# A change to a kernel

A Trainium2 kernel in Tile for eight cores. Each change is traced through the code before it is run; then its result is given, and at the end why.

## The inputs

From the reference program:

~~~python
kernel_name = 'mk_xattn_ffn_d1_seqx_r8_776fa1'
_drawn_inputs = setup_float32
def setup_float32(seed: int=0):
    np.random.seed(seed)
    _w = jnp.asarray
    def _rec_inputs():
        import jax
        import jax.numpy as jnp
        _rk = jax.random.key(0)
        x = 7.22e-05 + 1 * jax.random.normal(jax.random.fold_in(_rk, 1), (16, 128, 256), jnp.float32)
        _lenS = 128 - jax.random.randint(jax.random.fold_in(_rk, 7), (16,), 0, max(1, 128 // 4) + 1, jnp.int32)
        _lenS2 = 128 - jax.random.randint(jax.random.fold_in(_rk, 8), (16,), 0, max(1, 128 // 4) + 1, jnp.int32)
        _ctx_512P = jax.random.normal(jax.random.fold_in(_rk, 11), (16, 16, 64), jnp.float32)
        _ctx_512c = jax.random.dirichlet(jax.random.fold_in(_rk, 511), 0.3 * jnp.ones((16,), jnp.float32), (16, 128))
        _ctx_512t = jnp.einsum('bsk,bkd->bsd', _ctx_512c, _ctx_512P)
        _ctx_512t = _ctx_512t * jax.lax.rsqrt(jnp.mean(jnp.square(_ctx_512t)) + 1e-12) * 0.953939
        ctx_512 = -0.000514642 + 1.00011 * (_ctx_512t + 0.3 * jax.random.normal(jax.random.fold_in(_rk, 611), (16, 128, 64), jnp.float32))
        return (x, ctx_512)
    x, ctx_512 = _rec_inputs()
    def _L0_xattn_setup():
        import jax, jax.numpy as jnp
        import numpy as np
        import math
        NUM_Q_HEADS = 32
        NUM_KV_HEADS = 8
        key = jax.random.key(0)
        k1, k2, k3 = jax.random.split(key, 3)
        B, S, E = (2, 256, 256)
        kv_E = NUM_KV_HEADS * (E // NUM_Q_HEADS)
        q = jax.random.normal(k1, (B, S, E), dtype=jnp.float32)
        k = jax.random.normal(k2, (B, S, kv_E), dtype=jnp.float32)
        v = jax.random.normal(k3, (B, S, kv_E), dtype=jnp.float32)
        return {'q': q, 'k': k, 'v': v}
    _L0_xattn_all = _L0_xattn_setup()
    _L0_xattn_in = {k: v for k, v in _L0_xattn_all.items() if k in ()}
    del _L0_xattn_all
    def _L0_ffn_setup():
        import jax, jax.numpy as jnp
        import numpy as np
        NUM_ACT = 2
        key = jax.random.key(0)
        k1, k2, k3, k4, k5 = jax.random.split(key, 5)
        B, S, D, I, E = (4, 64, 256, 512, 8)
        x = jax.random.normal(k1, (B, S, D), dtype=jnp.float32)
        gate_w = jax.random.normal(k2, (E, D), dtype=jnp.float32) * 0.02
        w1 = jax.random.normal(k3, (E, I, D), dtype=jnp.float32) * 0.02
        w2 = jax.random.normal(k4, (E, D, I), dtype=jnp.float32) * 0.02
        w3 = jax.random.normal(k5, (E, I, D), dtype=jnp.float32) * 0.02
        return {'x': x, 'gate_w': gate_w, 'w1': w1, 'w2': w2, 'w3': w3}
    _L0_ffn_all = _L0_ffn_setup()
    _L0_ffn_in = {k: v for k, v in _L0_ffn_all.items() if k in ('gate_w', 'w1', 'w2', 'w3')}
    del _L0_ffn_all
    return {'x': x, 'ctx_512': ctx_512, 'L0_ffn_gate_w': _L0_ffn_in['gate_w'], 'L0_ffn_w1': _L0_ffn_in['w1'], 'L0_ffn_w2': _L0_ffn_in['w2'], 'L0_ffn_w3': _L0_ffn_in['w3']}
def setup_float32(seed=0):
    import zlib
    import numpy as np
    out = dict(_drawn_inputs(seed))
    spreads = {}
    factors = {'L0_ffn_gate_w': 5.254, 'L0_ffn_w1': 4.615, 'L0_ffn_w2': 4.568, 'L0_ffn_w3': 4.567}
    for name, (base, spread) in spreads.items():
        noise = np.random.default_rng([zlib.crc32(name.encode()), seed]).standard_normal(out[name].shape)
        drawn = base * np.exp(spread * noise) if base else spread * noise
        out[name] = jnp.asarray(drawn.astype(out[name].dtype))
    for name, factor in factors.items():
        out[name] = (out[name] * factor).astype(out[name].dtype)
    return out
def setup_inputs():
    return {k: jnp.asarray(v).astype(jnp.bfloat16) for k, v in setup_float32(0).items()}
~~~

## The kernel

This version passes the check below.

~~~python
from contextlib import ExitStack
import numpy as np
import ml_dtypes
from concourse import bass, mybir
from concourse.kernels.custom_comms.operand import get_peer_info
from concourse.libnrt import ArmIdentity
AF = mybir.ActivationFunctionType
OP = mybir.AluOpType
AX = mybir.AxisListType
F32 = mybir.dt.float32
F16 = mybir.dt.float16
I32 = mybir.dt.int32
BF = mybir.dt.bfloat16
PSUM = bass.MemoryType.PSUM
R8 = ("core_a", "core_b", "hbm")
SCALE = float(1.0 / np.sqrt(8.0))
K2MAX = 198.0
def input_shard_spec():
    return {
        "x": (R8, None, None),
        "ctx_512": (R8, None, None),
        "L0_ffn_w1": (R8, None, None),
        "L0_ffn_w2": (R8, None, None),
        "L0_ffn_w3": (R8, None, None),
    }
def slow_path(tc, S):
    nc = tc.nc
    V, A, T, G = nc.vector, nc.scalar, nc.tensor, nc.gpsimd
    xs, cs, idf, gT, wall = S["xs"], S["cs"], S["idf"], S["gT"], S["wall"]
    with tc.tile_pool(name="sl", bufs=1) as sl, tc.tile_pool(name="sps", bufs=1, space=PSUM) as sp:
        q = sl.tile([128, 2, 256], F32, name="sq")
        kf = sl.tile([128, 2, 64], F32, name="skf")
        o = sl.tile([128, 2, 256], F32, name="so")
        mv = sl.tile([128, 2, 2], F32, name="smv")
        st = sl.tile([128, 6], F32, name="sst")
        r = sl.tile([128, 2], F32, name="sr")
        x1 = sl.tile([128, 2, 256], F32, name="sx1")
        xT = sl.tile([128, 2, 2, 128], BF, name="sxT")
        xT32 = sl.tile([128, 2, 2, 128], F32, name="sxT32")
        gt = sl.tile([128, 2, 8], F32, name="sgt")
        def ln(dst, src):
            for b in range(2):
                V.bn_stats(st[:], src[:, b, :])
                V.bn_aggr(mv[:, b, :], st[:])
            V.tensor_scalar(r[:], mv[:, :, 1], 1e-5, None, OP.add)
            for b in range(2):
                G.tensor_tensor(r[:, b:b + 1], r[:, b:b + 1], S["mh"], OP.pow)
            for b in range(2):
                V.tensor_scalar(dst[:, b, :], src[:, b, :], mv[:, b, 0:1], r[:, b:b + 1], OP.subtract, OP.mult)
        ln(q, xs)
        V.tensor_copy(kf[:], cs[:])
        qt = sl.tile([8, 5, 128], F32, name="sqt")
        mx = sl.tile([128, 4], F32, name="smx")
        pe = sl.tile([128, 4, 128], F32, name="spe")
        pt = sl.tile([128, 4, 128], F32, name="spt")
        sm = sl.tile([128, 4], F32, name="ssm")
        xk = sl.tile([128, 40], F32, name="sxk")
        ov = sl.tile([128, 32], F32, name="sov")
        ps5 = sp.tile([8, 4, 128], F32, name="sps5")
        ps6 = sp.tile([8, 128], F32, name="sps6")
        pss = sp.tile([128, 4, 128], F32, name="spss")
        pso = sp.tile([128, 4, 8], F32, name="spso")
        for b in range(2):
            with tc.For_i(0, 8, 1) as kh:
                V.tensor_copy(xk[:, 0:32], q[:, b, bass.ds(kh * 32, 32)])
                V.tensor_copy(xk[:, 32:40], kf[:, b, bass.ds(kh * 8, 8)])
                for g in range(4):
                    T.transpose(ps5[:, g, :], xk[:, g * 8:g * 8 + 8], idf)
                T.transpose(ps6[:], xk[:, 32:40], idf)
                V.tensor_copy(qt[:, 0:4, :], ps5[:])
                V.tensor_copy(qt[:, 4, :], ps6[:])
                for g in range(4):
                    T.matmul(pss[:, g, :], qt[:, g, :], qt[:, 4, :], start=True, stop=True)
                V.reduce_max(mx[:], pss[:], axis=AX.X)
                V.tensor_tensor(pe[:], pss[:], mx[:].unsqueeze(2).to_broadcast([128, 4, 128]), OP.subtract)
                A.activation(pe[:], pe[:], AF.Exp, scale=SCALE)
                V.reduce_sum(sm[:], pe[:], axis=AX.X)
                V.reciprocal(sm[:], sm[:])
                for g in range(4):
                    T.transpose(pss[:, g, :], pe[:, g, :], idf)
                V.tensor_copy(pt[:], pss[:])
                for g in range(4):
                    T.matmul(pso[:, g, :], pt[:, g, :], xk[:, 32:40], start=True, stop=True)
                V.tensor_tensor(ov[:].rearrange("p (g d) -> p g d", d=8), pso[:],
                                sm[:].unsqueeze(2).to_broadcast([128, 4, 8]), OP.mult)
                V.tensor_copy(o[:, b, bass.ds(kh * 32, 32)], ov[:])
        V.tensor_tensor(x1[:], o[:], xs[:], OP.add)
        ln(q, x1)
        tp = sp.tile([128, 2, 128], F32, name="stp")
        lg = sp.tile([128, 8], F32, name="slg")
        m8 = sl.tile([128, 8], F32, name="sm8")
        ex = sl.tile([128, 8], F32, name="sex")
        dn = sl.tile([128, 1], F32, name="sdn")
        for b in range(2):
            for k in range(2):
                T.transpose(tp[:, k, :], q[:, b, k * 128:(k + 1) * 128], idf)
            V.tensor_copy(xT32[:, :, b, :], tp[:])
            V.tensor_copy(xT[:, :, b, :], tp[:])
            for k in range(2):
                T.matmul(lg[:], xT32[:, k, b, :], gT[:, k, :], start=(k == 0), stop=(k == 1))
            V.max(m8[:], lg[:])
            V.tensor_scalar(ex[:], lg[:], m8[:, 0:1], None, OP.subtract)
            A.activation(ex[:], ex[:], AF.Exp)
            V.scalar_tensor_tensor(gt[:, b, :], lg[:], m8[:, 1:2], ex[:], OP.is_ge, OP.mult)
            V.reduce_sum(dn[:], gt[:, b, :], axis=AX.X)
            V.reciprocal(dn[:], dn[:])
            V.tensor_scalar(gt[:, b, :], gt[:, b, :], dn[:], None, OP.mult)
        we = sl.tile([128, 4, 768], BF, name="swe")
        ge = sl.tile([128, 2], F32, name="sge")
        s1 = sl.tile([128, 256], BF, name="ss1")
        hT = sl.tile([128, 4, 256], BF, name="shT")
        h13 = sp.tile([128, 2, 256], F32, name="sh13")
        yp = sp.tile([128, 2, 256], F32, name="syp")
        with tc.For_i(0, 8, 1) as e:
            for c in range(4):
                V.tensor_copy(we[:, c, :], wall[c][:, bass.ds(e, 1), :].rearrange("p o f -> p (o f)"))
            V.tensor_copy(ge[:], gt[:, :, bass.ds(e, 1)].rearrange("p b o -> p (b o)"))
            for c in range(4):
                for j in range(2):
                    for k in range(2):
                        T.matmul(h13[:, j, :], we[:, c, (j * 2 + k) * 128:(j * 2 + k + 1) * 128],
                                 xT[:, k].rearrange("p b t -> p (b t)"), start=(k == 0), stop=(k == 1))
                A.activation(s1[:], h13[:, 0, :], AF.Silu)
                V.tensor_tensor(hT[:, c, :], h13[:, 1, :], s1[:], OP.mult)
            for b in range(2):
                for c in range(4):
                    T.matmul(yp[:, b, :], hT[:, c, b * 128:(b + 1) * 128], we[:, c, 512:768], start=(c == 0), stop=(c == 3))
                V.scalar_tensor_tensor(x1[:, b, :], yp[:, b, :], ge[:, b:b + 1], x1[:, b, :], OP.mult, OP.add)
        for b in range(2):
            V.tensor_copy(S["ob"][b][:], x1[:, b, :])
def kernel(tc, ins, outs):
    nc = tc.nc
    x, ctx, gate = ins["x"], ins["ctx_512"], ins["L0_ffn_gate_w"]
    w1, w2, w3 = ins["L0_ffn_w1"], ins["L0_ffn_w2"], ins["L0_ffn_w3"]
    out = outs[0]
    V, A, T, G = nc.vector, nc.scalar, nc.tensor, nc.gpsimd
    ET = mybir.EngineType
    arms = [ArmIdentity(k, n=512) for k in range(512)]
    eye = np.eye(128, dtype=np.float32)
    up = np.triu(np.ones((128, 128), np.float32))
    one = np.ones((128, 128), np.float32)
    iot = np.tile(np.arange(1, 129, dtype=np.float32)[None], (128, 1))
    gm = np.zeros((128, 4), np.float32)
    for p in range(128):
        gm[p, (p // 8) % 4] = 1.0
    ca_d = nc.inline_tensor(eye.astype(np.float16), name="c_a")
    cs_d = nc.inline_tensor(np.concatenate([gm, np.full((128, 1), -0.5, np.float32), np.full((128, 1), np.e, np.float32), eye[:, 0:8]], 1).copy(), name="c_s")
    cb_d = nc.inline_tensor(np.concatenate([eye, up, one, iot], 1).astype(ml_dtypes.bfloat16), name="c_b")
    cf_d = nc.inline_tensor(eye.copy(), name="c_f")
    with tc.tile_pool(name="sb", bufs=1) as sb, tc.tile_pool(name="wk", bufs=2) as wk:
        cs = sb.tile([128, 2, 64], BF, name="cs")
        xs = sb.tile([128, 2, 256], BF, name="xs")
        cm4 = sb.tile([128, 14], F32, name="cm4")
        idh = sb.tile([128, 128], F16, name="idh")
        gw = sb.tile([8, 256], BF, name="gw")
        w1n = sb.tile([128, 4, 256], BF, name="w1n")
        w3n = sb.tile([128, 4, 256], BF, name="w3n")
        w2n = sb.tile([128, 2, 512], BF, name="w2n")
        cb = sb.tile([128, 512], BF, name="cb")
        cf = sb.tile([128, 128], F32, name="cf")
        nc.sync.dma_start(out=xs[:], in_=x.rearrange("b p d -> p b d"))
        nc.scalar.dma_start(out=cs[:], in_=ctx.rearrange("b p d -> p b d"))
        nc.sync.dma_start(out=idh[:], in_=ca_d[:])
        nc.scalar.dma_start(out=cm4[:], in_=cs_d[:])
        nc.sync.dma_start(out=cb[:], in_=cb_d[:])
        nc.sync.dma_start(out=w1n[:], in_=w1.rearrange("e (c p) d -> p (e c) d", p=128))
        nc.sync.dma_start(out=w3n[:], in_=w3.rearrange("e (c p) d -> p (e c) d", p=128))
        nc.sync.dma_start(out=w2n[:], in_=w2.rearrange("e (c p) i -> p (e c) i", p=128))
        nc.sync.dma_start(out=gw[:], in_=gate[:, :])
        nc.sync.dma_start(out=cf[:], in_=cf_d[:])
        idb, upt, ones, iota = cb[:, 0:128], cb[:, 128:256], cb[:, 256:384], cb[:, 384:512]
        mhe = sb.tile([128, 2], F32, name="mhe")
        idf, mh, ebase, id8 = cf[:], mhe[:, 0:1], mhe[:, 1:2], cm4[0:8, 6:14]
        G.memset(mhe[:, 0:1], -0.5)
        G.memset(mhe[:, 1:2], float(np.e))
        wmine = [sb.tile([128, 768], BF, name=f"wmine{c}") for c in range(4)]
        wall = [sb.tile([128, 8, 768], BF, name=f"wall{c}") for c in range(4)]
        qT = [sb.tile([128, 2, 128], F16, name=f"qT{b}") for b in range(2)]
        kpad = [[sb.tile([128, 4, 128], F16, name=f"kpad{b}{h}") for h in range(2)] for b in range(2)]
        va = sb.tile([128, 2, 8, 9], BF, name="va")
        gT = sb.tile([128, 2, 8], F32, name="gT")
        x1 = sb.tile([128, 2, 256], F32, name="x1")
        xn = [sb.tile([128, 256], BF, name=f"xn{b}") for b in range(2)]
        mk = [sb.tile([128, 8], BF, name=f"mk{b}") for b in range(2)]
        gb = [sb.tile([128, 8], BF, name=f"gb{b}") for b in range(2)]
        P = [sb.tile([128, 8, 128], BF, name=f"P{b}") for b in range(2)]
        ST = [sb.tile([128, 8, 128], BF, name=f"ST{b}") for b in range(2)]
        xg = [sb.tile([128, 2, 256], BF, name=f"xg{h}") for h in range(4)]
        PG = [sb.tile([128, 8, 128], BF, name=f"PG{b}") for b in range(2)]
        ob = [sb.tile([128, 256], BF, name=f"ob{b}") for b in range(2)]
        flag = sb.tile([128, 1], F32, name="flag")
        flags = sb.tile([128, 8, 1], F32, name="flags")
        redo = sb.tile([1, 1], I32, name="redo")
        cnti = sb.tile([1, 9], I32, name="cnti")
        warm = sb.tile([128, 512], BF, name="warm")
        lgh = [sb.tile([128, 8], F32, name=f"lgh{b}") for b in range(2)]
        m8 = [sb.tile([128, 8], F32, name=f"m8{b}") for b in range(2)]
        r2 = [sb.tile([128, 1], F32, name=f"r2{b}") for b in range(2)]
        mv2 = [sb.tile([128, 2], F32, name=f"mv2{b}") for b in range(2)]
        st2 = [sb.tile([128, 2, 6], F32, name=f"st2{b}") for b in range(2)]
        kmx = sb.tile([1, 1], F32, name="kmx")
        V.memset(warm[:], 0.0)
        G.memset(va[:], 1.0)
        G.memset(flag[:], 0.0)
        G.memset(cnti[:], 1)
        ged = sb.tile([128, 2], F32, name="ged")
        gdd = sb.tile([128, 2], F32, name="gdd")
        def gates_a(b):
            G.tensor_scalar(gdd[:, b:b + 1], m8[b][:, 1:2], m8[b][:, 0:1], r2[b][:], OP.subtract, OP.mult)
        def gates_p():
            G.tensor_tensor(ged[:], ebase.to_broadcast([128, 2]), gdd[:], OP.pow)
        def gates_b():
            u, w, g1, g2, gd = [wk.tile([128, 2], F32, name=f"gg{i}") for i in range(5)]
            t = [wk.tile([128, 8], F32, name="gt") for b in range(2)]
            return [
                lambda: [V.tensor_scalar(u[:], ged[:], 1.0, None, OP.add), V.tensor_scalar(w[:], ged[:], -1.0, 1.0, OP.mult, OP.add)],
                lambda: V.reciprocal(g1[:], u[:]),
                lambda: [V.tensor_tensor(g2[:], ged[:], g1[:], OP.mult), V.tensor_tensor(gd[:], w[:], g1[:], OP.mult)],
                lambda: [V.tensor_scalar(t[b][:], lgh[b][:], m8[b][:, 0:1], gd[:, b:b + 1], OP.is_ge, OP.mult) for b in range(2)],
                lambda: [V.scalar_tensor_tensor(gb[b][:], mk[b][:], g2[:, b:b + 1], t[b][:], OP.mult, OP.add) for b in range(2)],
            ]
        with tc.tile_pool(name="ps_tr", bufs=1, space=PSUM) as ptr, \
             tc.tile_pool(name="ps_av", bufs=2, space=PSUM) as pav, \
             tc.manual_schedule(engines={ET.PE, ET.Activation, ET.DVE, ET.Pool}):
            cst = ExitStack()
            cc = cst.enter_context(tc.collective(replica_groups=[list(range(8))], shared_outs=[w[:] for w in wall], sems=4))
            sct = ExitStack()
            psc = sct.enter_context(tc.tile_pool(name="ps_sc", bufs=2, space=PSUM))
            sm = ptr.tile([128, 512], F32, name="sm")
            every = [sb.tile([128, 8, 256], BF, name=f"every{b}") for b in range(2)]
            nc.scalar.preload_act_table(AF.Exp)
            def dummy(n, dst, w=240, o=144):
                for _ in range(n):
                    T.matmul(dst[:, o:o + w], warm[:, 0:128], warm[:, 0:w], start=True, stop=True)
            dummy(7, sm, 512, 0)
            def w_tr(c):
                tp = w_tr13(c)
                w_tr2(c, tp)
                return tp
            def w_tr13(c):
                tp = ptr.tile([128, 768], BF, name="tr")
                for wi, wn in ((0, w1n), (1, w3n)):
                    for k in range(2):
                        T.transpose(tp[:, (wi * 2 + k) * 128:(wi * 2 + k + 1) * 128], wn[:, c, k * 128:(k + 1) * 128], idb)
                return tp
            def w_tr2(c, tp):
                for k in range(2):
                    T.transpose(tp[:, 512 + k * 128:640 + k * 128], w2n[:, k, c * 128:(c + 1) * 128], idb)
            def w_cp(c, tp, eng, lo=0, hi=768):
                (A.copy if eng is A else V.tensor_copy)(wmine[c][:, lo:hi], tp[:, lo:hi])
            def w_trig(c):
                return cc.remote_dma_broadcast_einops(wall[c][:], wmine[c][:], remote_sem=cc.sems[c], repeat="R p f -> S p R f")
            def w_send(c, tp, eng):
                w_cp(c, tp, eng)
                return w_trig(c)
            csr = cs[:].rearrange("p b (k d) -> p b k d", d=8)
            kd = [wk.tile([128, 8, 4, 8], F16, name="kd") for b in range(2)]
            mv = [wk.tile([128, 2], F32, name="mv") for b in range(2)]
            rs1 = [wk.tile([128, 1], F32, name="rs1") for b in range(2)]
            kps, qps = {}, {}
            def kdup(b):
                V.tensor_copy(kd[b][:], csr[:, b].unsqueeze(2).to_broadcast([128, 8, 4, 8]))
            def ktr(b):
                for hf in range(2):
                    if b:
                        kps[b, hf] = sm[:].bitcast(F16)[:, hf * 128:hf * 128 + 128]
                    else:
                        kps[b, hf] = pav.tile([128, 128], F16, name="ops")[:]
                    T.transpose(kps[b, hf], kd[b][:, hf * 4:(hf + 1) * 4, :, :].rearrange("p k s d -> p (k s d)"), idh[:])
            def kmul(b, hf, gs, act=False):
                for g in gs:
                    if act:
                        A.activation(kpad[b][hf][:, g], kps[b, hf], AF.Copy, scale=cm4[:, g:g + 1])
                    else:
                        V.tensor_scalar(kpad[b][hf][:, g], kps[b, hf], cm4[:, g:g + 1], None, OP.mult)
            def qtr(b, pool, nm, copy):
                qps = pool.tile([128, 2, 128], F16, name=nm)
                for hf in range(2):
                    T.transpose(qps[:, hf, :], q[b][:, hf * 128:(hf + 1) * 128], idh[:])
                copy(qT[b][:], qps[:])
            scs, pts, opss = {}, {}, {}
            def qk(i):
                b, hf, rp = i // 4, (i // 2) % 2, i % 2
                sc = scs[i] = psc.tile([128, 2, 512], F32, name="sc")
                for g in range(4):
                    for rr in range(2):
                        r = rp * 2 + rr
                        T.matmul(sc[:, rr, g * 128:(g + 1) * 128],
                                 kpad[b][hf][32 * r:32 * r + 32, g, :],
                                 qT[b][32 * r:32 * r + 32, hf, :],
                                 start=True, stop=True, tile_position=(32 * r, 0))
            def ex(i):
                pts[i] = wk.tile([128, 2, 512], BF, name="pT", bufs=4)
                A.activation(pts[i][:], scs[i][:], AF.Exp, scale=SCALE)
            def new_ops(h):
                if h not in opss:
                    opss[h] = pav.tile([128, 512], F32, name="ops")
                return opss[h]
            def o9(h):
                return opss[h][:, 0:144].rearrange("p (h d) -> p h d", d=9)
            def av(i):
                b, hf, rp = i // 4, (i // 2) % 2, i % 2
                new_ops(i // 2)
                ops = o9(i // 2)
                for rr in range(2):
                    kh = rp * 2 + rr
                    for g in range(4):
                        T.matmul(ops[:, kh * 4 + g, :], pts[i][:, rr, g * 128:(g + 1) * 128], va[:, b, hf * 4 + kh, :], start=True, stop=True)
            xts = {}
            def half_ops(h):
                b, hf = h // 2, h % 2
                ops = o9(h)
                rs = wk.tile([128, 16], F32, name="rs", bufs=4)
                o = wk.tile([128, 16, 8], F32, name="o", bufs=4)
                xh = x1[:, b, hf * 128:(hf + 1) * 128]
                return [
                    lambda: V.reciprocal(rs[:], ops[:, 0:16, 8]),
                    lambda: V.tensor_tensor(o[:], ops[:, 0:16, 0:8], rs[:].unsqueeze(2).to_broadcast([128, 16, 8]), OP.mult),
                    lambda: V.tensor_tensor(xh, o[:].rearrange("p h d -> p (h d)"), xs[:, b, hf * 128:(hf + 1) * 128], OP.add),
                    lambda: V.bn_stats(st2[b][:, hf, :], xh),
                ]
            def half_a(h):
                for f in half_ops(h):
                    f()
            def half_t(h, copy, xps=None):
                b, hf = h // 2, h % 2
                xps = sm[:, 0:128] if xps is None else xps
                T.transpose(xps, x1[:, b, hf * 128:(hf + 1) * 128], idf)
                xts[h] = wk.tile([128, 128], F32, name="xT", bufs=4)
                copy(xts[h][:], xps)
            lg = [sm[:, 384:392], None]
            def half_l(h):
                T.matmul(lg[h // 2], xts[h][:], gT[:, h % 2, :], start=(h % 2 == 0), stop=(h % 2 == 1))
            ve2s, nmr = {}, {}
            def ln2_a(b):
                V.bn_aggr(mv2[b][:], st2[b][:].rearrange("p h s -> p (h s)"))
            def ln2_b(b):
                ve2s[b] = wk.tile([128, 1], F32, name="ve2")
                V.tensor_scalar(ve2s[b][:], mv2[b][:, 1:2], 1e-5, None, OP.add)
                G.tensor_tensor(r2[b][:], ve2s[b][:], mh, OP.pow)
            def xnorm_a(b):
                nmr[b] = wk.tile([128, 1], F32, name="nmr")
                V.tensor_scalar(nmr[b][:], mv2[b][:, 0:1], -1.0, r2[b][:], OP.mult, OP.mult)
            def xnorm_b(b):
                A.activation(xn[b][:], x1[:, b, :], AF.Identity, scale=r2[b][:], bias=nmr[b][:])
            def top2_a(b):
                V.max(m8[b][:], lg[b])
            def top2_b(b):
                V.tensor_scalar(mk[b][:], lg[b], m8[b][:, 1:2], None, OP.is_ge)
            pos = {}
            def cums(b):
                cums_a(b)
                cums_b(b)
            def cums_b(b):
                cps = yb[1][:, 8 * b:8 * b + 8]
                pos[b] = wk.tile([128, 8], F32, name="pos")
                V.tensor_tensor(pos[b][:], cps, mk[b][:], OP.mult)
            def cums_a(b):
                cps = yb[1][:, 8 * b:8 * b + 8]
                if b:
                    T.matmul(cps, ones, mk[0][:], start=True, stop=False)
                T.matmul(cps, upt, mk[b][:], start=(b == 0), stop=True)
            def hot(b, e0, e1, eng=V):
                for e in range(e0, e1):
                    eng.tensor_scalar(P[b][:, e, :], iota, pos[b][:, e:e + 1], None, OP.is_equal)
            st = [wk.tile([128, 6], F32, name="st") for b in range(2)]
            ve = [wk.tile([128, 1], F32, name="ve") for b in range(2)]
            q = [wk.tile([128, 256], F16, name="q") for b in range(2)]
            V.bn_stats(st[0][:], xs[:, 0, :])
            V.bn_aggr(mv[0][:], st[0][:])
            V.tensor_scalar(ve[0][:], mv[0][:, 1:2], 1e-5, None, OP.add)
            G.tensor_tensor(rs1[0][:], ve[0][:], mh, OP.pow)
            kdup(0)
            ktr(0)
            dummy(2, sm)
            V.tensor_scalar(q[0][:], xs[:, 0, :], mv[0][:, 0:1], rs1[0][:], OP.subtract, OP.mult)
            kmul(0, 0, range(4), act=True)
            kmul(0, 1, range(2))
            qtr(0, ptr, "tr", V.tensor_copy)
            dummy(2, sm)
            kmul(0, 1, range(2, 4))
            V.bn_stats(st[1][:], xs[:, 1, :])
            kdup(1)
            V.bn_aggr(mv[1][:], st[1][:])
            V.tensor_scalar(ve[1][:], mv[1][:, 1:2], 1e-5, None, OP.add)
            G.tensor_tensor(rs1[1][:], ve[1][:], mh, OP.pow)
            gmn = wk.tile([8, 1], F32, name="gmn")
            gwc = wk.tile([8, 256], F32, name="gwc")
            qk(0)
            ex(0)
            qk(1)
            ex(1)
            dummy(5, sm)
            ktr(1)
            tp = w_tr13(0)
            kmul(1, 0, range(4))
            V.tensor_scalar(q[1][:], xs[:, 1, :], mv[1][:, 0:1], rs1[1][:], OP.subtract, OP.mult)
            G.tensor_copy(va[:, :, :, 0:8], csr)
            qk(2)
            ex(2)
            w_tr2(0, tp)
            inc = w_send(0, tp, V)
            qk(3)
            ex(3)
            qtr(1, pav, "ops", V.tensor_copy)
            dummy(2, new_ops(0))
            av(0)
            V.reduce_sum(gmn[:], gw[:], axis=AX.X)
            kmul(1, 1, range(4))
            ks = wk.tile([128, 128], F32, name="ks")
            kr = wk.tile([128, 16], F32, name="kr")
            km = wk.tile([128, 1], F32, name="km")
            G.tensor_scalar(gmn[:], gmn[:], 1.0 / 256, None, OP.mult)
            G.tensor_scalar(gwc[:], gw[:], gmn[:], None, OP.subtract)
            G.tensor_tensor(ks[:], cs[:].rearrange("p b f -> p (b f)"), cs[:].rearrange("p b f -> p (b f)"), OP.mult)
            qk(4)
            ex(4)
            av(1)
            qk(5)
            ex(5)
            tp = w_tr(1)
            dummy(3, new_ops(1))
            half_a(0)
            w_send(1, tp, V)
            qk(6)
            ex(6)
            half_t(0, V.tensor_copy)
            av(2)
            dummy(5, opss[1])
            for k in range(2):
                T.transpose(sm[:, 432 + 8 * k:440 + 8 * k], gwc[:, k * 128:(k + 1) * 128], id8)
            V.tensor_copy(gT[:].rearrange("p k e -> p (k e)"), sm[:, 432:448])
            V.reduce_sum(kr[:], ks[:].rearrange("p (k d) -> p k d", d=8), axis=AX.X)
            V.reduce_max(km[:], kr[:], axis=AX.X)
            qk(7)
            ex(7)
            nc.scalar.preload_act_table(AF.Silu)
            sct.close()
            psy = sct.enter_context(tc.tile_pool(name="ps_y", bufs=1, space=PSUM))
            yb = [psy.tile([128, 512], F32, name=f"yb{i}") for i in range(4)]
            lg[1] = yb[2][:, 128:136]
            av(3)
            av(4)
            f1, f2, f3 = half_ops(1), half_ops(2), None
            f1[0]()
            f1[1]()
            av(5)
            f2[0]()
            f1[2]()
            f2[1]()
            f1[3]()
            trd = ptr.tile([128, 512], F32, name="tr")
            dummy(6, trd)
            av(6)
            f2[2]()
            av(7)
            f3 = half_ops(3)
            f3[0]()
            half_t(1, V.tensor_copy, trd[:, 0:128])
            half_t(2, A.copy, yb[2][:, 0:128])
            dummy(2, yb[0])
            tp = w_tr(2)
            half_l(0)
            f3[1]()
            f2[3]()
            w_cp(2, tp, A, 0, 384)
            f3[2]()
            ln2_a(0)
            half_t(3, A.copy, yb[3][:, 0:128])
            half_l(1)
            half_l(2)
            w_cp(2, tp, A, 384, 768)
            ln2_b(0)
            f3[3]()
            half_l(3)
            ln2_a(1)
            ln2_b(1)
            w_trig(2)
            top2_a(0)
            top2_b(0)
            cums_a(0)
            xnorm_a(0)
            xnorm_b(0)
            top2_a(1)
            cums_b(0)
            top2_b(1)
            dummy(2, yb[0])
            cums_a(1)
            for b in range(2):
                T.matmul(yb[1][:, 16:24], ones, mk[b][:], start=(b == 0), stop=(b == 1))
            tp = w_tr(3)
            gates_a(0)
            gates_a(1)
            gates_p()
            xnorm_a(1)
            xnorm_b(1)
            hot(0, 0, 1)
            cums_b(1)
            V.tensor_scalar(cnti[0:1, 0:8], yb[1][0:1, 16:24], 1.0, 128.0, OP.max, OP.min)
            hot(1, 0, 1)
            hot(0, 1, 2)
            hot(1, 1, 2)
            hot(0, 5, 8, G)
            cm = wk.tile([1, 1], F32, name="cm")
            V.reduce_max(cm[:], yb[1][0:1, 16:24], axis=AX.X)
            V.tensor_copy(lgh[1][:], lg[1])
            w_cp(3, tp, A)
            hot(0, 2, 4)
            hot(1, 2, 4)
            hb0 = [pav.tile([128, 512], F32, name="ops") for i in range(2)]
            for t in hb0:
                dummy(1, t, 512, 0)
            dummy(1, yb[0])
            _, vals = nc.values_load_multi_w_load_instructions(
                cnti[:], engines=[ET.PE], min_val=1, max_val=128,
                skip_runtime_bounds_check_because="DVE clamps the counts to 1..128")
            nreg = []
            def shapes(es):
                rs = [T.shape_register(e) for e in es]
                nreg.extend(rs)
                one = (vals[8], vals[8])
                T.move_shape(rs, [[(vals[8], vals[e]), one, one, one] for e in es])
            hb0.append(ptr.tile([128, 512], F32, name="tr"))
            gxt = [(yb[0][:, 0:256], yb[1][:, 0:256]), (yb[2][:, 0:256], yb[2][:, 256:512]),
                   (yb[3][:, 0:256], yb[3][:, 256:512]), (yb[2][:, 0:256], yb[2][:, 256:512])]
            def gather(p, bs=(0, 1)):
                for b in bs:
                    for k in range(2):
                        T.matmul(gxt[p][k], xn[b][:, k * 128:(k + 1) * 128],
                                 P[b][:, p * 2:p * 2 + 2, :].rearrange("p e s -> p (e s)"),
                                 start=(b == 0 and (k == 0 or p == 0)), stop=(b == 1 and (k == 1 or p == 0)))
            gather(0)
            A.copy(xg[0][:, 0, :], gxt[0][0])
            V.tensor_copy(xg[0][:, 1, :], gxt[0][1])
            gather(1)
            shapes(range(4))
            shapes(range(4, 8))
            A.copy(xg[1][:].rearrange("p k s -> p (k s)"), yb[2][:])
            hot(0, 4, 5)
            hot(1, 4, 6)
            gops = gates_b()
            for c in range(3):
                cc.wait_inc(cc.sems[c], inc, acquire=[wall[c][:]])
            w_trig(3)
            cc.wait_inc(cc.sems[3], inc, acquire=[wall[3][:]])
            yp = [yb[0], yb[1], yb[3], yb[2]]
            hb = [t[:].rearrange("p (a j s) -> p a j s", a=2, j=2) for t in hb0]
            def up_unit(n, c, p):
                h = hb[n % 3]
                for j in range(2):
                    e = p * 2 + j
                    for hh in range(2):
                        for k in range(2):
                            o_ap, x_ap = h[:, hh, j, :], xg[p][:, k, j * 128:(j + 1) * 128]
                            o_ap, x_ap = o_ap.shape_from_register(nreg[e]), x_ap.shape_from_register(nreg[e])
                            T.matmul(o_ap, wall[c][:, e, hh * 256 + k * 128:hh * 256 + (k + 1) * 128], x_ap, start=(k == 0), stop=(k == 1))
                s1 = wk.tile([128, 2, 128], BF, name="s1", bufs=3)
                A.activation(s1[:], h[:, 0], AF.Silu)
                hT = wk.tile([128, 2, 128], BF, name="hT", bufs=4)
                V.tensor_tensor(hT[:], h[:, 1], s1[:], OP.mult)
                return c, p, hT
            def down_unit(c, p, hT):
                for j in range(2):
                    T.matmul(yp[p][:, j * 256:(j + 1) * 256], hT[:, j, :], wall[c][:, p * 2 + j, 512:768],
                             start=(c == 0 and j == 0), stop=(c == 3 and j == 1))
            order = [(c, p) for c0 in (0, 2) for p0 in (0, 2) for c in (c0, c0 + 1) for p in (p0, p0 + 1)]
            queue = []
            ysb = [[sb.tile([128, 256], BF, name=f"ysb{p}{j}") for j in range(2)] for p in range(4)]
            stp = sm[:].bitcast(BF).rearrange("p (e t) -> p e t", e=8)
            fin = [sm[:, 0:256], yb[0][:, 0:256]]
            def st_tr(b):
                for e in range(8):
                    T.transpose(stp[:, e, :], PG[b][:, e, :], idb)
            def st_cp(b, h, copy):
                copy(ST[b][:, h * 4:h * 4 + 4, :], stp[:, h * 4:h * 4 + 4, :])
            def evac(p):
                A.copy(ysb[p][0][:], yp[p][:, 0:256])
                (A.copy if p == 3 else V.tensor_copy)(ysb[p][1][:], yp[p][:, 256:512])
            def comb(p, bs=(0, 1)):
                for b in bs:
                    for j in range(2):
                        T.matmul(fin[b], ST[b][:, 2 * p + j, :], ysb[p][j][:], start=(p == 0 and j == 0), stop=(p == 3 and j == 1))
            for n, (c, p) in enumerate(order):
                queue.append(up_unit(n, c, p))
                if n == 0:
                    gather(2)
                    dummy(1, hb0[2], 512, 0)
                    V.tensor_copy(lgh[0][:], lg[0])
                    hot(1, 6, 8)
                if n == 1:
                    A.copy(xg[2][:].rearrange("p k s -> p (k s)"), yb[3][:])
                    gather(3)
                if n == 2:
                    A.copy(xg[3][:].rearrange("p k s -> p (k s)"), yb[2][:])
                for _ in range(2):
                    if gops:
                        gops.pop(0)()
                if n == 2:
                    if not gops:
                        for b in range(2):
                            for h in range(2):
                                G.tensor_tensor(PG[b][:, h * 4:h * 4 + 4, :], P[b][:, h * 4:h * 4 + 4, :],
                                                gb[b][:, h * 4:h * 4 + 4].unsqueeze(2).to_broadcast([128, 4, 128]), OP.mult)
                if n == 5:
                    T.transpose(sm[0:1, 0:128], km[:], idf)
                    V.reduce_max(kmx[:], sm[0:1, 0:128], axis=AX.X)
                    V.tensor_scalar(cm[:], cm[:], 128.5, None, OP.is_gt)
                    V.scalar_tensor_tensor(flag[0:1, :], kmx[:], K2MAX, cm[:], OP.is_gt, OP.add)
                if n in (8, 11):
                    b = (n - 8) // 3
                    st_tr(b)
                    st_cp(b, 0, V.tensor_copy)
                if n in (9, 12):
                    st_cp((n - 9) // 3, 1, A.copy)
                if n >= 2:
                    c, p, hT = queue.pop(0)
                    down_unit(c, p, hT)
                if n in (13, 14):
                    evac(n - 13)
                if n == 15:
                    comb(0)
            c, p, hT = queue.pop(0)
            down_unit(c, p, hT)
            evac(p)
            comb(1)
            c, p, hT = queue.pop(0)
            down_unit(c, p, hT)
            evac(p)
            comb(2)
            comb(3)
            cst.close()
            ov = out.rearrange("(r b) p d -> p r b d", b=2)
            def publish(src, fl=False):
                with tc.collective(replica_groups=[list(range(8))], shared_outs=[t[:] for t in every] + [flags[:]] * fl, sems=2 + fl) as cc:
                    if fl:
                        incf = cc.remote_dma_broadcast_einops(flags[:], flag[:], remote_sem=cc.sems[2], repeat="R p f -> S p R f")
                    for b in range(2):
                        src(b)
                        inc = cc.remote_dma_broadcast_einops(every[b][:], ob[b][:], remote_sem=cc.sems[b], repeat="R p f -> S p R f")
                    for b in range(2):
                        cc.wait_inc(cc.sems[b], inc, acquire=[every[b][:]])
                    if fl:
                        cc.wait_inc(cc.sems[2], incf, acquire=[flags[:]])
                nc.sync.dma_start(out=ov[:, :, 0, :], in_=every[0][:])
                nc.scalar.dma_start(out=ov[:, :, 1, :], in_=every[1][:])
            home = {(a.node_id_4, a.logical): a.pa for a in arms}
            half = [sb.tile([128, 8, 256], BF, name=f"half{i}") for i in range(4)]
            parts = [slice(0, 64), slice(64, 128)]
            with tc.collective(replica_groups=[list(range(8))], shared_outs=[t[:] for t in half] + [flags[:]], sems=5) as cc:
                incf = cc.remote_dma_broadcast_einops(flags[:], flag[:], remote_sem=cc.sems[4], repeat="R p f -> S p R f")
                for b in range(2):
                    V.tensor_tensor(ob[b][:], fin[b], x1[:, b, :], OP.add)
                for arm in tc.SwitchCoreId([ET.Pool, ET.SP, ET.Activation], n=512):
                    rank = arm.logical % 8
                    peers = [home[arm.node_id_4, arm.logical - rank + r] for r in range(8)]
                    if rank:
                        to = get_peer_info(arm.pa, peers[0])
                        for i in range(4):
                            b, ps = i // 2, parts[i % 2]
                            cc.remote_dma(half[i][ps, rank, :], ob[b][ps, :], remote_sem=cc.sems[i], pid=to.peer_pid,
                                          routing_id=to.peer_routing_id, dma_engine_mask=to.peer_dma_mask)
                    else:
                        total = sum(bin(get_peer_info(p, peers[0]).peer_dma_mask).count("1") for p in peers[1:])
                        for i in range(4):
                            cc.wait_inc(cc.sems[i], total, acquire=[half[i][:]])
                        for b, q in ((0, nc.sync), (1, nc.scalar)):
                            q.dma_start(out=ov[:, 0, b, :], in_=ob[b][:])
                        for i in range(4):
                            b, ps = i // 2, parts[i % 2]
                            (nc.scalar if i % 2 else nc.sync).dma_start(out=ov[ps, 1:8, b, :], in_=half[i][ps, 1:8, :])
                cc.wait_inc(cc.sems[4], incf, acquire=[flags[:]])
            V.reduce_max(redo[:], flags[0:1, :, 0], axis=AX.X)
            sct.close()
        slow = nc.values_load(redo[:], min_val=0, max_val=2)
        with tc.If(slow != 0):
            slow_path(tc, dict(xs=xs, cs=cs, idf=idf, mh=mh, gT=gT, wall=wall, ob=ob))
            publish(lambda b: None)
~~~

## The check

Each version is built for the chip and then run in the instruction-level simulator with its race detector on. The run must end, and the outputs must be finite and agree with the reference within bounds. A version can fail by a data race, a semaphore race, a deadlock, NaN or inf, wrong values, a read of memory that it has not written, or a refusal by the build. The simulator fills memory that was never written with NaN and refuses most reads of bytes that still belong to an earlier tile. Tile gives a tile its slot at its first write; tiles of one tag take their slots in the order in which the code first writes them, while other ready work may be reordered; a deadlock over slots is found when the kernel is built.

## Change 1, to the kernel above

~~~diff
--- before.py
+++ after.py
@@ -419,22 +419,22 @@
             qk(5)
             ex(5)
             tp = w_tr(1)
-            dummy(3, new_ops(1))
             half_a(0)
             w_send(1, tp, V)
             qk(6)
             ex(6)
+            dummy(3, new_ops(1))
             half_t(0, V.tensor_copy)
+            V.reduce_sum(kr[:], ks[:].rearrange("p (k d) -> p k d", d=8), axis=AX.X)
+            V.reduce_max(km[:], kr[:], axis=AX.X)
             av(2)
-            dummy(5, opss[1])
+            qk(7)
+            ex(7)
+            nc.scalar.preload_act_table(AF.Silu)
             for k in range(2):
                 T.transpose(sm[:, 432 + 8 * k:440 + 8 * k], gwc[:, k * 128:(k + 1) * 128], id8)
             V.tensor_copy(gT[:].rearrange("p k e -> p (k e)"), sm[:, 432:448])
-            V.reduce_sum(kr[:], ks[:].rearrange("p (k d) -> p k d", d=8), axis=AX.X)
-            V.reduce_max(km[:], kr[:], axis=AX.X)
-            qk(7)
-            ex(7)
-            nc.scalar.preload_act_table(AF.Silu)
+            dummy(5, opss[1])
             sct.close()
             psy = sct.enter_context(tc.tile_pool(name="ps_y", bufs=1, space=PSUM))
             yb = [psy.tile([128, 512], F32, name=f"yb{i}") for i in range(4)]
@@ -526,15 +526,21 @@
             def gather(p, bs=(0, 1)):
                 for b in bs:
                     for k in range(2):
-                        T.matmul(gxt[p][k], xn[b][:, k * 128:(k + 1) * 128],
-                                 P[b][:, p * 2:p * 2 + 2, :].rearrange("p e s -> p (e s)"),
-                                 start=(b == 0 and (k == 0 or p == 0)), stop=(b == 1 and (k == 1 or p == 0)))
+                        if p == 0:
+                            T.matmul(gxt[p][k], xn[b][:, k * 128:(k + 1) * 128],
+                                     P[b][:, 0:2, :].rearrange("p e s -> p (e s)"), start=(b == 0), stop=(b == 1))
+                            continue
+                        for j in range(2):
+                            e = p * 2 + j
+                            T.matmul(gxt[p][k][:, j * 128:(j + 1) * 128].shape_from_register(nreg[e]), xn[b][:, k * 128:(k + 1) * 128],
+                                     P[b][:, e, :].shape_from_register(nreg[e]),
+                                     start=(b == 0 and k == 0 and j == 0), stop=(b == 1 and k == 1 and j == 1))
             gather(0)
             A.copy(xg[0][:, 0, :], gxt[0][0])
             V.tensor_copy(xg[0][:, 1, :], gxt[0][1])
-            gather(1)
             shapes(range(4))
             shapes(range(4, 8))
+            gather(1)
             A.copy(xg[1][:].rearrange("p k s -> p (k s)"), yb[2][:])
             hot(0, 4, 5)
             hot(1, 4, 6)
~~~

### Trace

1. The diff by hunk.
 - `dummy(3, new_ops(1))` moves behind `qk(6)`/`ex(6)`: PE queue, tag "ops", columns 144:384.
 - The two reductions into `kr`, `km` move ahead of `av(2)`: DVE, SBUF only.
 - `qk(7)`, `ex(7)` and the Silu preload move ahead of the `gwc` transposes into `sm[:, 432:448]`; `dummy(5, opss[1])` moves behind the `gT` copy.
 - `gather(p)` for p > 0 becomes one matmul per expert half, with output and moving operand cut to `nreg[e]` columns: `yb[2]`, `yb[3]`, `yb[2]`.
 - `gather(1)` moves behind both `shapes` calls.

2. Tag "ops" has two slots. First writes near the move: the `qtr(1, pav, "ops", ...)` tile, then `new_ops(0)`, then `new_ops(1)`. The third needs the slot of the `qtr` tile, whose last reader is the DVE copy into `qT[1]`. That copy stands before `kmul(1, 1, ...)`, earlier on the DVE queue than anything that needs `opss[1]`. Does `half_a(0)` need the moved dummy? It reads `opss[0]`, filled by `av(0)` and `av(1)`. The order of first writes is unchanged, so no cycle arises.

3. `V.reduce_sum(kr[:], ks[:]...)` now runs earlier on DVE. `ks` is written by `G.tensor_tensor(ks[:], ...)`, printed before `qk(4)`, and Pool waits for nothing that follows the reduction on DVE. `km` has its reader at n == 5. Nothing breaks.

4. `qk(7)` uses tag "sc" with two slots: it takes the slot of i = 5, freed by `ex(5)`, queued on ACT ahead. The transposes then write `sm` 432:448; `half_t(0)` holds 0:128 of the same bank, and Tile orders engines on a bank. `dummy(5, opss[1])` writes columns 144:384 while `av(2)` and `av(3)` fill 0:144. Each of these matmuls is a closed start/stop group, so cleared written-bits harm no open sum. All users of `psc` still precede `sct.close()`. The hunk holds.

5. Are the registers ready for `gather(1)`? `shapes(range(4))` gives `nreg[0..3]` and `shapes(range(4, 8))` gives `nreg[4..7]`, both now ahead. Experts are e = 2, 3 for p = 1, 4, 5 for p = 2, and 6, 7 for p = 3. The operands are a 128-column PSUM slice and `P[b][:, e, :]`, the same two-dimensional form that `up_unit` cuts. PE order places the move before use. Hot masks for 2..3 are written before, `hot(0, 2, 4)` and `hot(1, 2, 4)`.

6. Accumulation flags for p = 1, bank `yb[2]`: start only at b = 0, k = 0, j = 0, stop at b = 1, k = 1, j = 1. The start clears the bits of the whole 2 KiB bank; later first writes to other columns overwrite and b = 1 adds, as the Trainium skill's PSUM page describes. Columns are disjoint among the four (k, j) runs, so the sums inside the counts are right.

7. Who writes the columns outside the counts? The old matmul covered 256 columns per k, thus all 512 of the bank. The new one writes n(e) columns in each run of 128. The 256 tokens choose 2 of 8 experts: 512 picks, 64 per expert on average; the counts are clamped to at most 128. With 60 for e = 2, columns 60:128 and 316:384 receive nothing.

8. The reader is unchanged: `A.copy(xg[1][:].rearrange("p k s -> p (k s)"), yb[2][:])`, all 512 columns. Earlier writes to `yb[2]`: `half_t(2, ..., yb[2][:, 0:128])` and `lg[1] = yb[2][:, 128:136]`. Columns 136:512 of this tile have no other writer: the `dummy` calls with a `yb` target name only `yb[0]`.

9. Could something else make these bytes valid? PSUM holds `sm`, one "tr" slot, two "ops" slots and four banks of "sc", which is eight. `ps_y` opens after `sct.close()` and takes the four "sc" banks. So columns 316:384 of `yb[2]` still belong to an earlier score tile. The hidden-layer tiles get full-width `dummy(1, t, 512, 0)` writes before their cut matmuls; `yb[2]` gets none.

10. Does it matter that `up_unit` cuts `xg` to the same counts? The values beyond never reach an output, but the copy itself reads the stale bytes. `yb[3]` repeats the case at n == 1, with only 0:128 written by `half_t(3)`.

11. Weighing: slots, registers and flags close. The copy of `yb[2][:]` reads bytes not written under that tile whenever a count of expert 2 or 3 is below 128, practically certain here and independent of schedule. A refused read at that copy is the forecast; NaN there is the weaker alternative.

Verdict before the run: it reads memory that it has not written, or goes out of bounds (chance of passing: 5 in 100).

### Result

The version read memory that it had not written, or went out of bounds.

~~~text
concourse.bass_interp.WorkerFailure: Worker process crashed during simulation: 1 (exit code 1), 2 (exit code 1), 3 (exit code 1), 5 (exit code 1), 6 (exit code 1), 7 (exit code 1)
Worker 1 raised RuntimeError: Attempt to read data for psum tensor yb2_441 (id: 20) accessed memory that's potentially conflicting with
- sc_415 (line 284, id: 17)
(The other workers' errors are in this exception's `raised`, and on stderr.)
~~~

## Trying a fix

Steps 7 to 10 found it: `yb2_441` (id 20) is `yb[2]`, and `sc_415` (id 17) is the earlier score tile. The same slip sits in `yb[3]`. The repair tried here supplies one full-width write of each bank after `lg[1]` is last read and before `gather(1)`.

~~~diff
--- before.py
+++ after.py
@@ -512,4 +512,6 @@
                 dummy(1, t, 512, 0)
             dummy(1, yb[0])
+            for t in (yb[2], yb[3]):
+                dummy(1, t, 512, 0)
             _, vals = nc.values_load_multi_w_load_instructions(
                 cnti[:], engines=[ET.PE], min_val=1, max_val=128,
~~~

Both banks get 512 zero columns on all partitions, so the copies into `xg[1]`, `xg[2]` and `xg[3]` read bytes of their own tile. `lgh[1]` is copied first, and PE waits for that copy without a cycle. Each dummy is a closed group, and the gathers reopen their bank with start. No space is added. A hidden fault in the cut operands or moved registers remains the main risk, a small one because `up_unit` uses the same form. Chance of passing: 88 in 100.

The patched version passed the check.

The pass confirms that full-width writes to `yb[2]` and `yb[3]` suffice, without a run on a chip. The patch makes the copied bytes belong to `yb[2]` and `yb[3]` and keeps the cut gathers. By the code no output depends on the added zeros, so it only quiets the check. It adds two matmuls, and `gather(0)` now queues behind a write that waits for the `lgh[1]` copy. Placing that write after `gather(0)` would avoid this (not run). No run tested the moved reductions, score tile or dummies alone.

## Why change 1 failed

The deciding rule comes from the check: most reads of bytes that still belong to an earlier tile are refused, this copy of `yb[2]` among them. Before the change, the matmul over `P[b][:, p * 2:p * 2 + 2, :]` wrote 256 columns per k, 512 in all, ahead of the same copy.

By the code, a chip would copy stale PSUM data into `xg[1]` columns that `up_unit` cuts away with the same `nreg[e]`, so only the checker objects (not run).

The trace in hindsight. Steps 7 to 9 decided it: cut columns, a whole-bank reader, and a bank inherited from "sc".

Recounted: 256 tokens times 2 picks over 8 experts is 64 on average; `sm`, "tr", two "ops" and four "sc" banks make 8; for an example count of 60, 316:384 has no writer.

Step 2's doubt about slots is settled, since a program was built. The second place in step 10, `yb[3]` copied at n == 1, was not named by the printed message; the patched version fills that bank as well, so no run shows it failing by itself. Step 10 already held that the values beyond the counts reach no output.

To carry over. When a matmul's output is cut to a register count, check that every reader of that PSUM tile is cut alike, or that the remaining columns were written under the same tile name, above all where the bank came from a closed pool.
